# A change to a kernel

A Trainium2 kernel in Tile for eight cores. Each change is traced through the code before it is run; then its result is given, and at the end why.

## The inputs

From the reference program:

~~~python
kernel_name = 'mk_xattn_ffn_d1_seqx_r4_939086'
~~~

The reference program's inputs, by name, type and shape, before any split over the cores:

~~~text
x: bfloat16 [16, 128, 256]
ctx_1024: bfloat16 [16, 128, 256]
L0_xattn_w_q: bfloat16 [256, 256]
L0_xattn_w_kv: bfloat16 [256, 32]
L0_xattn_w_concat: bfloat16 [256, 256]
L0_ffn_attn_nw: bfloat16 [256]
L0_ffn_attn_nb: bfloat16 [256]
L0_ffn_wg: bfloat16 [256, 8]
L0_ffn_inter_w: bfloat16 [8, 256, 1024]
L0_ffn_inter_b: bfloat16 [8, 1024]
L0_ffn_output_w: bfloat16 [8, 1024, 256]
L0_ffn_output_b: bfloat16 [8, 256]
L0_ffn_res_inter_w: bfloat16 [256, 1024]
L0_ffn_res_inter_b: bfloat16 [1024]
L0_ffn_res_output_w: bfloat16 [1024, 256]
L0_ffn_res_output_b: bfloat16 [256]
L0_ffn_res_coef: bfloat16 [256, 2]
~~~

## The kernel

This version passes the check below. Lines that stand in the diff are not repeated here, as marked.

~~~python
import concourse.bass as bass
from concourse import mybir
F32 = mybir.dt.float32
BF = mybir.dt.bfloat16
FP = mybir.dt.float16
U32 = mybir.dt.uint32
AF = mybir.ActivationFunctionType
ALU = mybir.AluOpType
AX = mybir.AxisListType
EIGHT = ("core_a", "core_b", "hbm")
def input_shard_spec():
    return {
        "x": (EIGHT, None, None),
        "ctx_1024": (EIGHT, None, None),
        "L0_ffn_inter_w": (EIGHT, None, None),
        "L0_ffn_inter_b": (EIGHT, None),
        "L0_ffn_output_w": (EIGHT, None, None),
        "L0_ffn_output_b": (EIGHT, None),
    }
def kernel(tc, ins, outs):
    nc = tc.nc
    v, s, g, pe = nc.vector, nc.scalar, nc.gpsimd, nc.tensor
    out = outs[0]
    from contextlib import ExitStack
# ... lines 25 to 33 stand in the diff
        wq_raw = ct([128, 2, 256], BF, "wq_raw")
        wkv = ct([128, 2, 32], BF, "wkv")
        wc = ct([128, 2, 256], BF, "wc")
        gb16 = ct([128, 2, 2], BF, "gb16")
        wgc16 = ct([128, 2, 10], BF, "wgc16")
        rw1 = ct([128, 2, 1024], BF, "rw1")
        rw2 = ct([128, 8, 256], BF, "rw2")
        ew1 = ct([128, 2, 1024], BF, "ew1")
        ew2 = ct([128, 8, 256], BF, "ew2")
        rb1 = ct([4, 2, 128], BF, "rb1")
        eb1 = ct([4, 2, 128], BF, "eb1")
        rb2 = ct([1, 256], BF, "rb2")
# ... lines 46 to 52 stand in the diff
        nc.sync.dma_start(out=gb16[:, 0, :], in_=ins["L0_ffn_attn_nw"].rearrange("(k p) -> p k", p=128))
        nc.sync.dma_start(out=wgc16[:, :, 0:8], in_=ins["L0_ffn_wg"].rearrange("(k p) f -> p k f", p=128))
        nc.sync.dma_start(out=wgc16[:, :, 8:10], in_=ins["L0_ffn_res_coef"].rearrange("(k p) f -> p k f", p=128))
        nc.sync.dma_start(out=gb16[:, 1, :], in_=ins["L0_ffn_attn_nb"].rearrange("(k p) -> p k", p=128))
        nc.sync.dma_start(out=rw1[:], in_=ins["L0_ffn_res_inter_w"].rearrange("(k p) f -> p k f", p=128))
        nc.sync.dma_start(out=rb1[:], in_=ins["L0_ffn_res_inter_b"].rearrange("(a c p) -> c a p", a=2, p=128))
        nc.sync.dma_start(out=eb1[:], in_=ins["L0_ffn_inter_b"].rearrange("o (a c p) -> (o c) a p", a=2, p=128))
        nc.sync.dma_start(out=ew1[:], in_=ins["L0_ffn_inter_w"][0].rearrange("(k p) f -> p k f", p=128))
        nc.sync.dma_start(out=ew2[:], in_=ins["L0_ffn_output_w"][0].rearrange("(k p) f -> p k f", p=128))
# ... lines 62 to 71 stand in the diff
        vaug = ct([128, 2, 17], FP, "vaug")
        v.memset(wkr[:], 0.0)
        v.memset(wqp[:], 0.0)
        v.memset(vaug[:], 1.0)
        v.memset(negm[:], 0.0)
# ... lines 77 to 108 stand in the diff
        m_all = ct([128, 8, 16], BF, "m_all")
        eo_my = [ct([128, 256], FP, f"eo_my{h}") for h in range(2)]
        eo_all = [ct([128, 8, 256], FP, f"eo_all{h}") for h in range(2)]
        o_my = [ct([128, 256], BF, f"o_my{b}") for b in range(2)]
        o_all = [ct([128, 8, 256], BF, f"o_all{b}") for b in range(2)]
        cc = st.enter_context(
            tc.collective(
                replica_groups=[list(range(8))],
                shared_outs=[t[:] for t in (*y_all, m_all, *eo_all, *o_all)],
                sems=7,
            )
        )
        nsem = [0]
        def gather(dst, src):
            sem = cc.sems[nsem[0]]
            nsem[0] += 1
# ... lines 125 to 227 stand in the diff
            o3 = B[4 * b][:, 0:272].rearrange("p (h d) -> p h d", d=17)
            v.reciprocal(rd[:, b], o3[:, :, 16])
            v.tensor_tensor(o[:, b], o3[:, :, 0:16], rd[:, b].unsqueeze(2).to_broadcast([128, 16, 16]), op=ALU.mult)
        x1 = [B[2][:, 0:256], B[6][:, 0:256]]
        raw = [B[3][:, 0:10], B[7][:, 0:10]]
        def own_part(b):
            MM(x1[b], lhsT=idb[:], rhs=x_sb[:, b], start=True, stop=False)
            for k in range(2):
# ... lines 236 to 250 stand in the diff
        s1 = ct([128, 2], F32, "s1")
        nm = ct([128, 2], F32, "nm")
# ... lines 253 to 293 stand in the diff
            for k in range(2):
                MM(B[0][:, 256 * k + 128 * b : 256 * k + 128 * b + 128], lhsT=y_my[b][:, 128 * k : 128 * k + 128], rhs=idb[:], start=True, stop=True)
        d = ct([128, 2, 10], F32, "d")
        cm = ct([128, 2], F32, "cm")
# ... lines 298 to 407 stand in the diff
        for b in range(2):
            for e in range(8):
                MM(cps[b], lhsT=cw[2 * e][:, 128 * b : 128 * b + 128], rhs=eo_all[0][:, e, :], start=e == 0, stop=False)
        o4 = out.rearrange("(r b) p f -> b p r f", b=2)
        for b in range(2):
            for e in range(8):
                MM(cps[b], lhsT=cw[2 * e + 1][:, 128 * b : 128 * b + 128], rhs=eo_all[1][:, e, :], start=False, stop=e == 7)
            v.scalar_tensor_tensor(o_my[b][:], cps[b], w1[:, b : b + 1], base[:, b], op0=ALU.mult, op1=ALU.add)
            gather(o_all[b], o_my[b])
            nc.sync.dma_start(out=o4[b], in_=o_all[b][:])
~~~

## The check

Each version is built for the chip and then run in the instruction-level simulator with its race detector on. The run must end, and the outputs must be finite and agree with the reference within bounds. A version can fail by a data race, a semaphore race, a deadlock, NaN or inf, wrong values, a read of memory that it has not written, or a refusal by the build. The simulator fills memory that was never written with NaN and refuses most reads of bytes that still belong to an earlier tile. Tile gives a tile its slot at its first write; tiles of one tag take their slots in the order in which the code first writes them, while other ready work may be reordered; a deadlock over slots is found when the kernel is built. The race detector takes semaphore waits and drains, with what follows from them, as order. Queue order serves between TensorE's matmuls and transposes, except in the row-tile case below; on another engine it does not order a compute instruction's write after an earlier compute instruction's read, whatever the distance. It also counts as data races, when nothing orders them, two engines on one PSUM bank and 32-partition quadrant, reads included; two matmuls from different row tiles of one tiling mode into one bank and quadrant; and two Pool instructions in which different Q7 cores both read or both write the same 16 partitions, the cores being counted from each operand's start partition. A wait on an engine's compute instruction covers its earlier compute instructions. Most reads of SBUF or PSUM bytes last written under another tensor's name are refused, padding included.

## Change 1, to the kernel above

~~~diff
--- before.py
+++ after.py
@@ -25,9 +25,11 @@
     with ExitStack() as st:
         cst = st.enter_context(tc.sbuf_pool(name="cst", bufs=1))
         psp = st.enter_context(tc.psum_pool(name="psp", bufs=1))
+        st.enter_context(tc.manual_schedule(engines={mybir.EngineType.PE, mybir.EngineType.Activation, mybir.EngineType.DVE, mybir.EngineType.Pool}))
         def ct(shape, dt, name):
             return cst.tile(shape, dt, name=name)
-        B = [psp.tile([128, 512], F32, name=f"B{i}") for i in range(8)]
+        BB = [psp.tile([128, 1024], F32, name=f"BB{i}") for i in range(4)]
+        B = [BB[i // 2][:, 512 * (i % 2) : 512 * (i % 2) + 512] for i in range(8)]
         MM = pe.matmul
         x_sb = ct([128, 2, 256], BF, "x_sb")
         c_sb = ct([128, 2, 256], BF, "c_sb")
@@ -46,7 +48,7 @@
         eb2 = ct([1, 256], BF, "eb2")
         nc.sync.dma_start(out=x_sb[:], in_=ins["x"].rearrange("b p f -> p b f"))
         s.dma_start(out=c_sb[:], in_=ins["ctx_1024"].rearrange("b p f -> p b f"))
-        g.dma_start(out=wkv[:], in_=ins["L0_xattn_w_kv"].rearrange("(k p) f -> p k f", p=128))
+        nc.sync.dma_start(out=wkv[:], in_=ins["L0_xattn_w_kv"].rearrange("(k p) f -> p k f", p=128))
         nc.sync.dma_start(out=wq_raw[:], in_=ins["L0_xattn_w_q"].rearrange("(k p) f -> p k f", p=128))
         tc.keep_in_program_order(s.preload_act_table_set("natural_log_exp_and_others"))
         nc.sync.dma_start(out=wc[:], in_=ins["L0_xattn_w_concat"].rearrange("(k p) f -> p k f", p=128))
@@ -62,10 +64,16 @@
         nc.sync.dma_start(out=rw2[:], in_=ins["L0_ffn_res_output_w"].rearrange("(k p) f -> p k f", p=128))
         nc.sync.dma_start(out=rb2[:], in_=ins["L0_ffn_res_output_b"].rearrange("(o f) -> o f", o=1))
         nc.sync.dma_start(out=eb2[:], in_=ins["L0_ffn_output_b"][:, :])
-        pid = v.partition_id()
         idb = ct([128, 128], BF, "idb")
         g.memset(idb[:], 1.0)
         g.affine_select(out=idb[:], in_=idb[:], pattern=[[-1, 128]], compare_op=ALU.is_equal, fill=0.0, base=0, channel_multiplier=1)
+        ones_b = ct([128, 256], BF, "ones_b")
+        v.memset(ones_b[:], 1.0)
+        pid = v.partition_id()
+        def warm(n, bank):
+            for _ in range(n):
+                MM(B[bank][:, 0:256], lhsT=ones_b[:, 0:128], rhs=ones_b[:], start=True, stop=True)
+        warm(8, 7)
         wqp = ct([128, 2, 16, 32], BF, "wqp")
         wkr = ct([128, 2, 4, 32], BF, "wkr")
         negm = ct([128, 2, 4, 32], FP, "negm")
@@ -77,32 +85,11 @@
         eps = ct([128, 2], F32, "eps")
         v.memset(eps[:, 0:1], 1e-5)
         v.memset(eps[:, 1:2], 1e-17)
-        ones_f = ct([128, 128], F32, "ones_f")
-        v.memset(ones_f[:], 1.0)
-        ones_b = ct([128, 128], BF, "ones_b")
-        v.memset(ones_b[:], 1.0)
         esel = ct([128, 4, 128], FP, "esel")
         g.memset(esel[:], 1.0)
         for j in range(4):
             blk = esel[32 * j : 32 * j + 32]
             g.affine_select(out=blk, in_=blk, pattern=[[-1, 4], [0, 128]], compare_op=ALU.is_equal, fill=0.0, base=0, channel_multiplier=1)
-        tri = ct([128, 128], BF, "tri")
-        g.memset(tri[:], 1.0)
-        g.affine_select(out=tri[:], in_=tri[:], pattern=[[1, 128]], compare_op=ALU.is_gt, fill=0.0, base=0, channel_multiplier=-1)
-        cpre = ct([128, 16, 8], BF, "cpre")
-        qi = ct([128, 16, 8], mybir.dt.int32, "qi")
-        qf = ct([128, 16, 8], F32, "qf")
-        g.iota(qi[:], pattern=[[8, 16], [1, 8]], base=1024, channel_multiplier=-1)
-        v.tensor_single_scalar(qi[:], qi[:], 7, op=ALU.bitwise_and)
-        v.tensor_copy(qf[:], qi[:])
-        g.affine_select(out=qf[:], in_=qf[:], pattern=[[8, 16], [0, 8]], compare_op=ALU.is_gt, fill=1.0, base=0, channel_multiplier=-1)
-        g.tensor_single_scalar(cpre[:], qf[:], 0.0, op=ALU.is_equal)
-        iota8 = ct([128, 8], U32, "iota8")
-        g.iota(iota8[:], pattern=[[1, 8]], base=0, channel_multiplier=0)
-        iotas = ct([128, 256], FP, "iotas")
-        g.iota(iotas[:], pattern=[[-1, 256]], base=512, channel_multiplier=0, allow_small_or_imprecise_dtypes=True)
-        iotak = ct([128, 16], F32, "iotak")
-        g.iota(iotak[:], pattern=[[128, 16]], base=0, channel_multiplier=1, allow_small_or_imprecise_dtypes=True)
         y_my = [ct([128, 256], FP, f"y_my{b}") for b in range(2)]
         y_all = [ct([128, 8, 256], FP, f"y_all{b}") for b in range(2)]
         m_my = ct([128, 16], BF, "m_my")
@@ -125,103 +112,105 @@
             inc = cc.remote_dma_broadcast_einops(dst[:], src[:], remote_sem=sem, repeat="R p f -> S p R f")
             cc.wait_inc(sem, inc, acquire=[dst[:]])
         cT = ct([128, 2, 2, 128], BF, "cT")
-        for b in range(2):
-            for k in range(2):
-                MM(B[0][:, 256 * k + 128 * b : 256 * k + 128 * b + 128], lhsT=c_sb[:, b, 128 * k : 128 * k + 128], rhs=idb[:], start=True, stop=True)
-        v.tensor_copy(wkr[:, :, :, 0:16], wkv[:, :, 0:16].unsqueeze(2).to_broadcast([128, 2, 4, 16]))
         bs = ct([128, 2, 6], F32, "bs")
         mv = ct([128, 2, 2], F32, "mv")
         rs = ct([128, 2], F32, "rs")
         xn = ct([128, 2, 256], FP, "xn")
         xnT = ct([128, 2, 2, 128], FP, "xnT")
         qT = ct([128, 2, 512], FP, "qT")
+        kT = ct([128, 256], FP, "kT")
+        wcT = ct([128, 2, 2, 128], BF, "wcT")
+        xrT = ct([128, 2, 2, 128], BF, "xrT")
+        for b in range(2):
+            for k in range(2):
+                MM(B[0][:, 256 * k + 128 * b : 256 * k + 128 * b + 128], lhsT=c_sb[:, b, 128 * k : 128 * k + 128], rhs=idb[:], start=True, stop=True)
+        warm(2, 7)
         for b in range(2):
             v.bn_stats(bs[:, b], x_sb[:, b])
             v.bn_aggr(mv[:, b], bs[:, b])
             s.activation(rs[:, b : b + 1], mv[:, b, 1:2], AF.Ln, bias=eps[:, 0:1])
             s.activation(rs[:, b : b + 1], rs[:, b : b + 1], AF.Exp, scale=-0.5)
-        s.copy(cT[:].rearrange("p k b f -> p (k b f)"), B[0][:])
-        v.tensor_single_scalar(wqp[:].rearrange("p k h d -> p (k h) d")[:, :, 0:16], wq_raw[:].rearrange("p k (h d) -> p (k h) d", d=16), 0.25, op=ALU.mult)
-        for b in range(2):
+        def normed(b):
             v.tensor_scalar(xn[:, b], x_sb[:, b], mv[:, b, 0:1], rs[:, b : b + 1], op0=ALU.subtract, op1=ALU.mult)
             for k in range(2):
-                MM(B[1][:, 256 * b + 128 * k : 256 * b + 128 * k + 128], lhsT=xn[:, b, 128 * k : 128 * k + 128], rhs=idb[:], start=True, stop=True)
-        for k in range(2):
-            MM(B[3][:, 0:256], lhsT=wkr[:, k].rearrange("p a b -> p (a b)"), rhs=cT[:, k].rearrange("p b f -> p (b f)"), start=k == 0, stop=k == 1)
-        for b in range(2):
-            for k in range(2):
-                MM(B[3][:, 256 + 16 * b : 272 + 16 * b], lhsT=cT[:, k, b], rhs=wkv[:, k, 16:32], start=k == 0, stop=k == 1)
-        kT = ct([128, 256], FP, "kT")
-        s.copy(xnT[:, 0].rearrange("p k f -> p (k f)"), B[1][:, 0:256])
-        s.copy(kT[:], B[3][:, 0:256])
-        v.tensor_copy(vaug[:, :, 0:16], B[3][:, 256:288].rearrange("p (b d) -> p b d", b=2))
-        v.tensor_copy(xnT[:, 1].rearrange("p k f -> p (k f)"), B[1][:, 256:512])
-        for b in range(2):
+                MM(B[1 + b][:, 128 * k : 128 * k + 128], lhsT=xn[:, b, 128 * k : 128 * k + 128], rhs=idb[:], start=True, stop=True)
+        def queries(b):
             for gi in range(4):
                 for k in range(2):
                     MM(B[4 + b][:, 128 * gi : 128 * gi + 128], lhsT=wqp[:, k, 4 * gi : 4 * gi + 4].rearrange("p a b -> p (a b)"), rhs=xnT[:, b, k], start=k == 0, stop=k == 1)
-            s.copy(qT[:, b], B[4 + b][:])
-        def scores(b, js):
-            for gi in range(4):
-                for j in js:
-                    MM(B[4 * b + j][:, 128 * gi : 128 * gi + 128], lhsT=qT[32 * j : 32 * j + 16, b, 128 * gi : 128 * gi + 128], rhs=kT[32 * j : 32 * j + 16, 128 * b : 128 * b + 128], start=True, stop=True)
-        wt = ct([128, 2, 20], F32, "wt")
-        wsp = ct([128, 2, 2, 10], FP, "wsp")
-        wwsp = ct([128, 2, 2, 10], FP, "wwsp")
-        wcT = ct([128, 2, 2, 128], BF, "wcT")
-        xrT = ct([128, 2, 2, 128], BF, "xrT")
-        gb = ct([128, 2, 2], F32, "gb")
-        v.tensor_copy(gb[:], gb16[:])
-        gw, nb = gb[:, 0, :], gb[:, 1, :]
-        cmb = ct([128, 20], F32, "cmb")
-        for i in range(2):
-            v.tensor_tensor(wt[:, :, 10 * i : 10 * i + 10], wgc16[:], gb[:, i].unsqueeze(2).to_broadcast([128, 2, 10]), op=ALU.mult)
+        normed(0)
+        s.copy(cT[:].rearrange("p k b f -> p (k b f)"), B[0])
+        s.copy(xnT[:, 0].rearrange("p k f -> p (k f)"), B[1][:, 0:256])
+        v.tensor_copy(wkr[:, :, :, 0:16], wkv[:, :, 0:16].unsqueeze(2).to_broadcast([128, 2, 4, 16]))
+        normed(1)
+        v.tensor_single_scalar(wqp[:].rearrange("p k h d -> p (k h) d")[:, :, 0:16], wq_raw[:].rearrange("p k (h d) -> p (k h) d", d=16), 0.25, op=ALU.mult)
+        v.tensor_copy(xnT[:, 1].rearrange("p k f -> p (k f)"), B[2][:, 0:256])
         for k in range(2):
-            MM(B[2][:, 0:20], lhsT=ones_f[:], rhs=wt[:, k], start=k == 0, stop=k == 1)
-        for b in range(2):
-            for k in range(2):
-                MM(B[7][:, 256 * b + 128 * k : 256 * b + 128 * k + 128], lhsT=x_sb[:, b, 128 * k : 128 * k + 128], rhs=idb[:], start=True, stop=True)
+            MM(B[3][:, 0:256], lhsT=wkr[:, k].rearrange("p a b -> p (a b)"), rhs=cT[:, k].rearrange("p b f -> p (b f)"), start=k == 0, stop=k == 1)
+        s.copy(kT[:], B[3][:, 0:256])
+        queries(0)
+        s.copy(qT[:, 0, 0:256], B[4][:, 0:256])
+        v.tensor_copy(qT[:, 0, 256:512], B[4][:, 256:512])
         for kd in range(2):
             for kf in range(2):
                 MM(B[6][:, 256 * kf + 128 * kd : 256 * kf + 128 * kd + 128], lhsT=wc[:, kd, 128 * kf : 128 * kf + 128], rhs=idb[:], start=True, stop=True)
-        v.tensor_copy(cmb[:], B[2][:, 0:20])
+        def scores(b):
+            for gi in range(4):
+                for j in range(4):
+                    MM(B[4 * b + j][:, 128 * gi : 128 * gi + 128], lhsT=qT[32 * j : 32 * j + 16, b, 128 * gi : 128 * gi + 128], rhs=kT[32 * j : 32 * j + 16, 128 * b : 128 * b + 128], start=True, stop=True)
+        scores(0)
+        queries(1)
+        s.copy(qT[:, 1], B[5])
+        s.copy(wcT[:].rearrange("p a b f -> p (a b f)"), B[6])
+        for b in range(2):
+            for k in range(2):
+                MM(B[7][:, 256 * b + 128 * k : 256 * b + 128 * k + 128], lhsT=x_sb[:, b, 128 * k : 128 * k + 128], rhs=idb[:], start=True, stop=True)
+        for b in range(2):
+            for k in range(2):
+                MM(B[4][:, 16 * b : 16 * b + 16], lhsT=cT[:, k, b], rhs=wkv[:, k, 16:32], start=k == 0, stop=k == 1)
+        wt = ct([128, 2, 20], F32, "wt")
+        wth = ct([128, 2, 2, 20], FP, "wth")
         wcen = ct([128, 2, 10], F32, "wcen")
-        v.scalar_tensor_tensor(wcen[:], cmb[:, 0:10].unsqueeze(1).to_broadcast([128, 2, 10]), -1.0 / 256.0, wt[:, :, 0:10], op0=ALU.mult, op1=ALU.add)
-        v.tensor_copy(wsp[:, :, 0], wcen[:])
-        v.tensor_tensor(wsp[:, :, 1], wcen[:], wsp[:, :, 0], op=ALU.subtract)
-        s.copy(wcT[:].rearrange("p a b f -> p (a b f)"), B[6][:])
-        for kd in range(2):
-            for i in range(2):
-                for kf in range(2):
-                    MM(B[2][:, 32 + 10 * kd : 42 + 10 * kd], lhsT=wcT[:, kf, kd], rhs=wsp[:, kf, i], start=i == 0 and kf == 0, stop=i == 1 and kf == 1)
-        v.tensor_copy(wwsp[:, :, 0], B[2][:, 32:52].rearrange("p (k f) -> p k f", k=2))
-        v.tensor_tensor(wwsp[:, :, 1], B[2][:, 32:52].rearrange("p (k f) -> p k f", k=2), wwsp[:, :, 0], op=ALU.subtract)
-        s.copy(xrT[:].rearrange("p b k f -> p (b k f)"), B[7][:])
-        scores(0, (0, 1))
-        scores(0, (2, 3))
-        scores(1, (0, 1))
-        scores(1, (2, 3))
+        wsp = ct([128, 2, 2, 10], FP, "wsp")
+        wwsp = ct([128, 2, 2, 10], FP, "wwsp")
+        gb = ct([128, 2, 2], F32, "gb")
+        cmb = ct([128, 20], F32, "cmb")
+        gw, nb = gb[:, 0, :], gb[:, 1, :]
+        g.tensor_copy(gb[:], gb16[:])
+        for i in range(2):
+            g.tensor_tensor(wt[:, :, 10 * i : 10 * i + 10], wgc16[:], gb[:, i].unsqueeze(2).to_broadcast([128, 2, 10]), op=ALU.mult)
+        g.tensor_copy(wth[:, :, 0], wt[:])
+        g.tensor_tensor(wth[:, :, 1], wt[:], wth[:, :, 0], op=ALU.subtract)
         mT = ct([128, 2, 128], FP, "mT")
         P = ct([128, 2, 4, 512], FP, "P")
         o = ct([128, 2, 16, 16], FP, "o")
         rd = ct([128, 2, 16], F32, "rd")
         oT = ct([128, 2, 2, 128], FP, "oT")
-        def maxima(b, js):
-            for j in js:
-                v.tensor_reduce(negm[:, b, j, 0:4], B[4 * b + j][:].rearrange("p (g k) -> p g k", g=4), axis=AX.X, op=ALU.max, negate=True)
-        def shifted(b, js):
-            lo, hi = 32 * js[0], 32 * js[-1] + 32
-            MM(B[4 * b + js[0]][lo:hi, 0:128], lhsT=negm[:, b, js[0] : js[-1] + 1].rearrange("p a b -> p (a b)"), rhs=idb[:], start=True, stop=True)
-            s.copy(mT[lo:hi, b], B[4 * b + js[0]][lo:hi, 0:128])
+        def maxima(b, j, n):
+            bank = BB[2 * b + j // 2]
+            lo = 512 * (j % 2)
+            if n == 1:
+                v.tensor_reduce(negm[:, b, j, 0:4], bank[:, lo : lo + 512].rearrange("p (g k) -> p g k", g=4), axis=AX.X, op=ALU.max, negate=True)
+            else:
+                v.tensor_reduce(negm[:, b, j : j + 2, 0:4], bank[:].rearrange("p (j g k) -> p j g k", j=2, g=4), axis=AX.X, op=ALU.max, negate=True)
+        def turned(b, j, n):
+            lo, hi = 32 * j, 32 * (j + n)
+            MM(B[4 * b + j][lo:hi, 0:128], lhsT=negm[:, b, j : j + n].rearrange("p a b -> p (a b)"), rhs=idb[:], start=True, stop=True)
+        def mcopy(eng, b, j, n):
+            lo, hi = 32 * j, 32 * (j + n)
+            (s.copy if eng is s else v.tensor_copy)(mT[lo:hi, b], B[4 * b + j][lo:hi, 0:128])
+        def shifted(b, j0, n):
             for gi in range(4):
-                for j in js:
+                for j in range(j0, j0 + n):
                     MM(B[4 * b + j][:, 128 * gi : 128 * gi + 128], lhsT=esel[32 * j : 32 * j + 4, gi, :], rhs=mT[32 * j : 32 * j + 4, b], start=gi == 0, stop=False)
-            for j in js:
-                MM(B[4 * b + j][:], lhsT=kT[32 * j : 32 * j + 16, 128 * b : 128 * b + 128], rhs=qT[32 * j : 32 * j + 16, b], start=False, stop=True)
-                s.activation(P[:, b, j], B[4 * b + j][:], AF.Exp)
-        def values(b, js):
+            for j in range(j0, j0 + n):
+                MM(B[4 * b + j], lhsT=kT[32 * j : 32 * j + 16, 128 * b : 128 * b + 128], rhs=qT[32 * j : 32 * j + 16, b], start=False, stop=True)
+        def exps(b, j, n):
+            lo = 512 * (j % 2)
+            s.activation(P[:, b, j : j + n].rearrange("p j f -> p (j f)"), BB[2 * b + j // 2][:, lo : lo + 512 * n], AF.Exp)
+        def values(b, j0, n):
             o3 = B[4 * b][:, 0:272].rearrange("p (h d) -> p h d", d=17)
-            for j in js:
+            for j in range(j0, j0 + n):
                 for gi in range(4):
                     MM(o3[:, 4 * gi + j, :], lhsT=P[:, b, j, 128 * gi : 128 * gi + 128], rhs=vaug[:, b], start=True, stop=True)
         def normalise(b):
@@ -236,15 +225,15 @@
                 for i in range(2):
                     MM(raw[b], lhsT=xrT[:, b, k], rhs=wsp[:, k, i], start=k == 0 and i == 0, stop=False)
         def attended(b):
-            ov = o[:, b].rearrange("p h d -> p (h d)")
-            for k in range(2):
-                MM(B[4 * b + 1][:, 128 * k : 128 * k + 128], lhsT=ov[:, 128 * k : 128 * k + 128], rhs=idb[:], start=True, stop=True)
-            s.copy(oT[:, b].rearrange("p k f -> p (k f)"), B[4 * b + 1][:, 0:256])
             for k in range(2):
                 MM(x1[b], lhsT=oT[:, b, k], rhs=wc[:, k, :], start=False, stop=k == 1)
             for k in range(2):
                 for i in range(2):
                     MM(raw[b], lhsT=oT[:, b, k], rhs=wwsp[:, k, i], start=False, stop=k == 1 and i == 1)
+        def turn_o(b):
+            ov = o[:, b].rearrange("p h d -> p (h d)")
+            for k in range(2):
+                MM(B[4 * b + 1][:, 128 * k : 128 * k + 128], lhsT=ov[:, 128 * k : 128 * k + 128], rhs=idb[:], start=True, stop=True)
         bs2 = ct([128, 2, 6], F32, "bs2")
         mv2 = ct([128, 2, 2], F32, "mv2")
         s12 = ct([128, 2], F32, "s12")
@@ -253,41 +242,115 @@
         L = ct([128, 2, 10], F32, "L")
         mx = ct([128, 2, 8], F32, "mx")
         ix = ct([128, 2, 8], U32, "ix")
-        def norm_gate(b):
+        def stats(b):
             v.bn_stats(bs2[:, b], x1[b])
             v.bn_aggr(mv2[:, b], bs2[:, b])
+        def inv_std(b):
             s.activation(s12[:, b : b + 1], mv2[:, b, 1:2], AF.Ln, bias=eps[:, 1:2], scale=1.0 + 1e-12)
             s.activation(s12[:, b : b + 1], s12[:, b : b + 1], AF.Exp, scale=-0.5)
+        def gate(b):
             v.scalar_tensor_tensor(nm[:, b : b + 1], mv2[:, b, 0:1], -1.0, s12[:, b : b + 1], op0=ALU.mult, op1=ALU.mult)
             v.scalar_tensor_tensor(L[:, b], raw[b], s12[:, b : b + 1], cmb[:, 10:20], op0=ALU.mult, op1=ALU.add)
             v.max(mx[:, b], L[:, b, 0:8])
             v.max_index(ix[:, b], mx[:, b], L[:, b, 0:8])
             v.tensor_tensor(m_my[:, 8 * b : 8 * b + 8], iota8[:], ix[:, b, 0:1].to_broadcast([128, 8]), op=ALU.is_equal)
+        def tokens(b):
             s.activation(y_my[b][:], x1[b], AF.Identity, bias=nm[:, b : b + 1], scale=s12[:, b : b + 1])
-        maxima(0, (0, 1))
-        shifted(0, (0, 1))
-        maxima(0, (2, 3))
-        shifted(0, (2, 3))
-        values(0, (0, 1))
+        maxima(0, 0, 1)
+        turned(0, 0, 1)
+        mcopy(s, 0, 0, 1)
+        shifted(0, 0, 1)
+        maxima(0, 1, 1)
+        s.copy(xrT[:].rearrange("p b k f -> p (b k f)"), B[7])
+        turned(0, 1, 1)
+        mcopy(s, 0, 1, 1)
+        for k in range(2):
+            for i in range(2):
+                MM(B[6][:, 0:20], lhsT=ones_b[:, 0:128], rhs=wth[:, k, i], start=k == 0 and i == 0, stop=k == 1 and i == 1)
+        shifted(0, 1, 1)
+        exps(0, 0, 1)
+        v.tensor_copy(vaug[:, :, 0:16], B[4][:, 0:32].rearrange("p (b d) -> p b d", b=2))
+        v.tensor_copy(cmb[:], B[6][:, 0:20])
+        g.scalar_tensor_tensor(wcen[:], cmb[:, 0:10].unsqueeze(1).to_broadcast([128, 2, 10]), -1.0 / 256.0, wt[:, :, 0:10], op0=ALU.mult, op1=ALU.add)
+        g.tensor_copy(wsp[:, :, 0], wcen[:])
+        g.tensor_tensor(wsp[:, :, 1], wcen[:], wsp[:, :, 0], op=ALU.subtract)
+        tri = ct([128, 128], BF, "tri")
+        g.memset(tri[:], 1.0)
+        g.affine_select(out=tri[:], in_=tri[:], pattern=[[1, 128]], compare_op=ALU.is_gt, fill=0.0, base=0, channel_multiplier=-1)
+        cpre = ct([128, 16, 8], BF, "cpre")
+        qi = ct([128, 16, 8], mybir.dt.int32, "qi")
+        qf = ct([128, 16, 8], F32, "qf")
+        g.iota(qi[:], pattern=[[8, 16], [1, 8]], base=1024, channel_multiplier=-1)
+        v.tensor_single_scalar(qi[:], qi[:], 7, op=ALU.bitwise_and)
+        v.tensor_copy(qf[:], qi[:])
+        g.affine_select(out=qf[:], in_=qf[:], pattern=[[8, 16], [0, 8]], compare_op=ALU.is_gt, fill=1.0, base=0, channel_multiplier=-1)
+        g.tensor_single_scalar(cpre[:], qf[:], 0.0, op=ALU.is_equal)
+        iota8 = ct([128, 8], U32, "iota8")
+        g.iota(iota8[:], pattern=[[1, 8]], base=0, channel_multiplier=0)
+        iotas = ct([128, 256], FP, "iotas")
+        g.iota(iotas[:], pattern=[[-1, 256]], base=512, channel_multiplier=0, allow_small_or_imprecise_dtypes=True)
+        iotak = ct([128, 16], F32, "iotak")
+        g.iota(iotak[:], pattern=[[128, 16]], base=0, channel_multiplier=1, allow_small_or_imprecise_dtypes=True)
+        warm(4, 5)
+        scores(1)
+        exps(0, 1, 1)
+        maxima(0, 2, 2)
+        turned(0, 2, 2)
+        mcopy(s, 0, 2, 2)
+        values(0, 0, 1)
+        shifted(0, 2, 2)
+        exps(0, 2, 2)
+        values(0, 1, 1)
+        for kd in range(2):
+            for i in range(2):
+                for kf in range(2):
+                    MM(B[1][:, 32 + 10 * kd : 42 + 10 * kd], lhsT=wcT[:, kf, kd], rhs=wsp[:, kf, i], start=i == 0 and kf == 0, stop=i == 1 and kf == 1)
+        warm(4, 1)
+        maxima(1, 0, 2)
+        turned(1, 0, 2)
+        mcopy(s, 1, 0, 2)
+        v.tensor_copy(wwsp[:, :, 0], B[1][:, 32:52].rearrange("p (k f) -> p k f", k=2))
+        v.tensor_tensor(wwsp[:, :, 1], B[1][:, 32:52].rearrange("p (k f) -> p k f", k=2), wwsp[:, :, 0], op=ALU.subtract)
+        shifted(1, 0, 2)
+        values(0, 2, 2)
         own_part(0)
-        maxima(1, (0, 1))
-        shifted(1, (0, 1))
-        values(0, (2, 3))
-        maxima(1, (2,))
-        shifted(1, (2,))
-        maxima(1, (3,))
-        shifted(1, (3,))
+        warm(3, 1)
+        maxima(1, 2, 1)
+        turned(1, 2, 1)
+        mcopy(s, 1, 2, 1)
+        exps(1, 0, 2)
+        shifted(1, 2, 1)
+        maxima(1, 3, 1)
+        turned(1, 3, 1)
+        mcopy(v, 1, 3, 1)
+        shifted(1, 3, 1)
+        warm(3, 1)
+        exps(1, 2, 1)
+        exps(1, 3, 1)
         normalise(0)
+        turn_o(0)
+        v.tensor_copy(oT[:, 0].rearrange("p k f -> p (k f)"), B[1][:, 0:256])
+        values(1, 0, 2)
+        values(1, 2, 1)
         attended(0)
-        values(1, (0, 1))
-        norm_gate(0)
+        stats(0)
+        inv_std(0)
+        values(1, 3, 1)
+        own_part(1)
+        warm(3, 0)
+        normalise(1)
+        turn_o(1)
+        s.copy(oT[:, 1].rearrange("p k f -> p (k f)"), B[5][:, 0:256])
+        gate(0)
+        tokens(0)
         gather(y_all[0], y_my[0])
-        values(1, (2, 3))
-        own_part(1)
-        normalise(1)
         attended(1)
-        norm_gate(1)
+        warm(4, 0)
+        stats(1)
+        inv_std(1)
+        gate(1)
         gather(m_all, m_my)
+        tokens(1)
         gather(y_all[1], y_my[1])
         aT = ct([128, 2, 2, 128], BF, "aT")
         for b in range(2):
@@ -298,110 +361,114 @@
         cs = ct([128, 2, 2], F32, "cs")
         w0 = ct([128, 2], F32, "w0")
         w1 = ct([128, 2], F32, "w1")
+        base = ct([128, 2, 256], F32, "base")
+        ms = ct([128, 2], F32, "ms")
+        for b in range(2):
+            s.activation(s1[:, b : b + 1], mv2[:, b, 1:2], AF.Ln, bias=eps[:, 0:1])
+        s.activation(s1[:], s1[:], AF.Exp, scale=-0.5)
         v.tensor_tensor(cm[:], L[:, :, 8], L[:, :, 9], op=ALU.max)
         v.tensor_tensor(d[:, :, 0:8], L[:, :, 0:8], mx[:, :, 0:1].to_broadcast([128, 2, 8]), op=ALU.subtract)
         v.tensor_tensor(d[:, :, 8:10], L[:, :, 8:10], cm[:].unsqueeze(2).to_broadcast([128, 2, 2]), op=ALU.subtract)
-        for b in range(2):
-            s.activation(s1[:, b : b + 1], mv2[:, b, 1:2], AF.Ln, bias=eps[:, 0:1])
-        s.activation(s1[:], s1[:], AF.Exp, scale=-0.5)
         s.activation(d[:], d[:], AF.Exp)
         tc.keep_in_program_order(s.preload_act_table_set("gelu_apprx_tanh_and_others"))
         for k in range(2):
             v.tensor_scalar(aT[:, k].rearrange("p b f -> p (b f)"), B[0][:, 256 * k : 256 * k + 256], gw[:, k : k + 1], nb[:, k : k + 1], op0=ALU.mult, op1=ALU.add)
-        base = ct([128, 2, 256], F32, "base")
-        ms = ct([128, 2], F32, "ms")
-        v.tensor_tensor(ms[:], mv2[:, :, 0], s1[:], op=ALU.mult)
+        v.scalar_tensor_tensor(ms[:], mv2[:, :, 0], -1.0, s1[:], op0=ALU.mult, op1=ALU.mult)
         v.tensor_scalar_add(s1[:], s1[:], 1.0)
-        for b in range(2):
-            v.tensor_scalar(base[:, b], x1[b], s1[:, b : b + 1], ms[:, b : b + 1], op0=ALU.mult, op1=ALU.subtract)
+        v.tensor_scalar(base[:, 0], x1[0], s1[:, 0:1], ms[:, 0:1], op0=ALU.mult, op1=ALU.add)
+        def hidden_bias(bias, banks):
+            for a in range(2):
+                MM(B[banks[a]], lhsT=bias[:, a], rhs=esel[0:4].rearrange("p a f -> p (a f)"), start=True, stop=False)
+        def hidden(wt1, x, banks, h, a):
+            for q in range(4):
+                ic = 4 * a + q
+                for k in range(2):
+                    MM(B[banks[a]][:, 128 * q : 128 * q + 128], lhsT=wt1[:, k, 128 * ic : 128 * ic + 128], rhs=x(k), start=False, stop=q == 3 and k == 1)
+            s.activation(h[:, 4 * a : 4 * a + 4].rearrange("p c f -> p (c f)"), B[banks[a]], AF.Gelu_apprx_tanh)
+        def second(dst, wt2, bias, h):
+            MM(dst, lhsT=ones_b[0:1, 0:128], rhs=bias[:], start=True, stop=False)
+            for ic in range(8):
+                MM(dst, lhsT=h[:, ic], rhs=wt2[:, ic, :], start=False, stop=ic == 7)
+        hr = [ct([128, 8, 128], BF, f"hr{b}") for b in range(2)]
+        he = [ct([128, 8, 128], BF, f"he{b}") for b in range(2)]
+        hidden_bias(rb1, (1, 3))
+        hidden_bias(rb1, (4, 5))
+        hidden(rw1, lambda k: aT[:, k, 0], (1, 3), hr[0], 0)
+        mf = m_all[:].rearrange("p r f -> p (r f)")
+        MM(B[7][:, 128:256], lhsT=mf, rhs=ones_b[:, 0:128], start=True, stop=True)
+        totb = ct([128, 128], BF, "totb")
+        v.tensor_copy(totb[:], B[7][:, 128:256])
+        s.activation(base[:, 1], x1[1], AF.Identity, bias=ms[:, 1:2], scale=s1[:, 1:2])
+        MM(B[7][:, 0:128], lhsT=tri[:], rhs=mf, start=True, stop=False)
+        MM(B[7][:, 0:128], lhsT=totb[:], rhs=cpre[:].rearrange("p c e -> p (c e)"), start=False, stop=True)
+        loc = B[7][:, 0:128].rearrange("p (c e) -> p c e", e=8)
+        key = ct([128, 16], F32, "key")
+        v.scalar_tensor_tensor(key[:].unsqueeze(2), m_all[:].rearrange("p r (b e) -> p (r b) e", e=8)[:, :, bass.ds(pid, 1)], 512.0, loc[:, :, bass.ds(pid, 1)], op0=ALU.mult, op1=ALU.subtract)
+        locs = ct([128, 16, 8], F32, "locs")
+        s.copy(locs[:].rearrange("p c e -> p (c e)"), B[7][:, 0:128])
+        oh = [ct([128, 256], FP, f"oh{c}") for c in range(16)]
+        order = [2 * r for r in range(8)] + [2 * r + 1 for r in range(8)]
+        for n, c in enumerate(order):
+            (g if n >= 14 else v).tensor_scalar(oh[c][:], iotas[:], key[:, c : c + 1], None, op0=ALU.is_equal)
+        hidden(rw1, lambda k: aT[:, k, 0], (1, 3), hr[0], 1)
+        for a in range(2):
+            hidden(rw1, lambda k: aT[:, k, 1], (4, 5), hr[1], a)
+        dT = [ct([128, 2, 128], BF, f"dT{h}") for h in range(2)]
+        dps = [(B[0][:, 0:128], B[2][:, 0:128]), (B[6][:, 0:128], B[7][:, 0:128])]
+        def dispatch(h):
+            for n, c in enumerate(order):
+                r, b = divmod(c, 2)
+                for k in range(2):
+                    MM(dps[h][k], lhsT=y_all[b][:, r, 128 * k : 128 * k + 128], rhs=oh[c][:, 128 * h : 128 * h + 128], start=n == 0, stop=n == 15)
+        eops = [B[2][:, 0:256], B[6][:, 0:256]]
+        dispatch(0)
+        v.tensor_scalar(dT[0][:, 0, :], dps[0][0], gw[:, 0:1], nb[:, 0:1], op0=ALU.mult, op1=ALU.add)
+        s.activation(dT[0][:, 1, :], dps[0][1], AF.Identity, bias=nb[:, 1:2], scale=gw[:, 1:2])
+        hidden_bias(eb1, (1, 3))
+        dispatch(1)
+        for a in range(2):
+            hidden(ew1, lambda k: dT[0][:, k], (1, 3), he[0], a)
+        gj = ct([128, 2, 8], F32, "gj")
+        gs = ct([128, 2], F32, "gs")
+        gi_ = ct([128, 2], F32, "gi_")
+        ov_ = ct([128, 2], F32, "ov_")
+        dg = ct([128, 2, 128], FP, "dg")
+        gbc = ct([128, 256], FP, "gbc")
+        v.tensor_tensor(gj[:], locs[:, bass.ds(2 * pid, 2), :], m_my[:].rearrange("p (b e) -> p b e", b=2), op=ALU.mult)
+        v.tensor_reduce(gs[:], gj[:], axis=AX.X, op=ALU.add)
+        v.tensor_scalar(ov_[:], gs[:], 256.0, 8192.0, op0=ALU.is_ge, op1=ALU.mult)
+        v.tensor_copy(gi_[:], ix[:, :, 0])
+        v.scalar_tensor_tensor(gs[:], gi_[:], 256.0, gs[:], op0=ALU.mult, op1=ALU.add)
+        v.tensor_tensor(gs[:], gs[:], ov_[:], op=ALU.add)
+        for b in range(2):
+            v.tensor_scalar(dg[:, b], idb[:], gs[:, b : b + 1], None, op0=ALU.mult)
+        for k in range(2):
+            v.tensor_scalar(dT[1][:, k, :], dps[1][k], gw[:, k : k + 1], nb[:, k : k + 1], op0=ALU.mult, op1=ALU.add)
+        MM(B[0][:, 256:512], lhsT=ones_b[:, 0:128], rhs=dg[:].rearrange("p b f -> p (b f)"), start=True, stop=True)
+        v.tensor_copy(gbc[:], B[0][:, 256:512])
+        cw = [ct([128, 256], FP, f"cw{k}") for k in range(16)]
+        def weights(ks):
+            for k in ks:
+                v.tensor_scalar(cw[k][:], gbc[:], iotak[:, k : k + 1], None, op0=ALU.is_equal)
+        hidden_bias(eb1, (4, 5))
+        hidden(ew1, lambda k: dT[1][:, k], (4, 5), he[1], 0)
+        second(eops[0], ew2, eb2, he[0])
+        s.copy(eo_my[0][:], eops[0])
+        gather(eo_all[0], eo_my[0])
+        hidden(ew1, lambda k: dT[1][:, k], (4, 5), he[1], 1)
+        weights(range(0, 16, 2))
+        second(eops[1], ew2, eb2, he[1])
+        v.tensor_copy(eo_my[1][:], eops[1])
+        gather(eo_all[1], eo_my[1])
         v.tensor_reduce(cs[:, :, 0], d[:, :, 0:8], axis=AX.X, op=ALU.add)
         v.tensor_reduce(cs[:, :, 1], d[:, :, 8:10], axis=AX.X, op=ALU.add)
         v.reciprocal(cs[:], cs[:])
         v.tensor_tensor(w0[:], d[:, :, 8], cs[:, :, 1], op=ALU.mult)
         v.tensor_tensor(w1[:], d[:, :, 9], cs[:, :, 1], op=ALU.mult)
         v.tensor_tensor(w1[:], w1[:], cs[:, :, 0], op=ALU.mult)
-        def hidden_bias(bias, banks):
-            for a in range(2):
-                MM(B[banks[a]][:], lhsT=bias[:, a], rhs=esel[0:4].rearrange("p a f -> p (a f)"), start=True, stop=False)
-        def hidden(wt1, x, banks, h):
-            for a in range(2):
-                for q in range(4):
-                    ic = 4 * a + q
-                    for k in range(2):
-                        MM(B[banks[a]][:, 128 * q : 128 * q + 128], lhsT=wt1[:, k, 128 * ic : 128 * ic + 128], rhs=x(k), start=False, stop=q == 3 and k == 1)
-                s.activation(h[:, 4 * a : 4 * a + 4].rearrange("p c f -> p (c f)"), B[banks[a]][:], AF.Gelu_apprx_tanh)
-        def second(dst, wt2, bias, h):
-            MM(dst, lhsT=ones_b[0:1, :], rhs=bias[:], start=True, stop=False)
-            for ic in range(8):
-                MM(dst, lhsT=h[:, ic], rhs=wt2[:, ic, :], start=False, stop=ic == 7)
-        hr = [ct([128, 8, 128], BF, f"hr{b}") for b in range(2)]
-        he = [ct([128, 8, 128], BF, f"he{b}") for b in range(2)]
-        hidden_bias(rb1, (1, 3))
-        hidden(rw1, lambda k: aT[:, k, 0], (1, 3), hr[0])
-        mf = m_all[:].rearrange("p r f -> p (r f)")
-        MM(B[7][:, 128:256], lhsT=mf, rhs=ones_b[:], start=True, stop=True)
-        totb = ct([128, 128], BF, "totb")
-        v.tensor_copy(totb[:], B[7][:, 128:256])
-        MM(B[7][:, 0:128], lhsT=tri[:], rhs=mf, start=True, stop=False)
-        MM(B[7][:, 0:128], lhsT=totb[:], rhs=cpre[:].rearrange("p c e -> p (c e)"), start=False, stop=True)
-        loc = B[7][:, 0:128].rearrange("p (c e) -> p c e", e=8)
-        key = ct([128, 16], F32, "key")
-        v.scalar_tensor_tensor(key[:].unsqueeze(2), m_all[:].rearrange("p r (b e) -> p (r b) e", e=8)[:, :, bass.ds(pid, 1)], 512.0, loc[:, :, bass.ds(pid, 1)], op0=ALU.mult, op1=ALU.subtract)
-        oh = [ct([128, 256], FP, f"oh{c}") for c in range(16)]
-        order = [2 * r for r in range(8)] + [2 * r + 1 for r in range(8)]
-        for n, c in enumerate(order):
-            (g if n >= 14 else v).tensor_scalar(oh[c][:], iotas[:], key[:, c : c + 1], None, op0=ALU.is_equal)
-        hidden_bias(rb1, (4, 5))
-        hidden(rw1, lambda k: aT[:, k, 1], (4, 5), hr[1])
-        dT = [ct([128, 2, 128], BF, f"dT{h}") for h in range(2)]
-        dps = [(B[0][:, 0:128], B[2][:, 0:128]), (B[6][:, 0:128], B[7][:, 384:512])]
-        def dispatch(h):
-            for n, c in enumerate(order):
-                r, b = divmod(c, 2)
-                for k in range(2):
-                    MM(dps[h][k], lhsT=y_all[b][:, r, 128 * k : 128 * k + 128], rhs=oh[c][:, 128 * h : 128 * h + 128], start=n == 0, stop=n == 15)
-        eops = [B[0][:, 256:512], B[2][:, 256:512]]
-        dispatch(0)
-        v.tensor_scalar(dT[0][:, 0, :], dps[0][0], gw[:, 0:1], nb[:, 0:1], op0=ALU.mult, op1=ALU.add)
-        s.activation(dT[0][:, 1, :], dps[0][1], AF.Identity, bias=nb[:, 1:2], scale=gw[:, 1:2])
-        hidden_bias(eb1, (1, 3))
-        hidden(ew1, lambda k: dT[0][:, k], (1, 3), he[0])
-        gj = ct([128, 2, 8], F32, "gj")
-        gs = ct([128, 2], F32, "gs")
-        gi_ = ct([128, 2], F32, "gi_")
-        ov_ = ct([128, 2], F32, "ov_")
-        v.tensor_tensor(gj[:], loc[:, bass.ds(2 * pid, 2), :], m_my[:].rearrange("p (b e) -> p b e", b=2), op=ALU.mult)
-        v.tensor_reduce(gs[:], gj[:], axis=AX.X, op=ALU.add)
-        v.tensor_scalar(ov_[:], gs[:], 256.0, 8192.0, op0=ALU.is_ge, op1=ALU.mult)
-        v.tensor_copy(gi_[:], ix[:, :, 0])
-        v.scalar_tensor_tensor(gs[:], gi_[:], 256.0, gs[:], op0=ALU.mult, op1=ALU.add)
-        v.tensor_tensor(gs[:], gs[:], ov_[:], op=ALU.add)
-        dg = ct([128, 2, 128], FP, "dg")
-        for b in range(2):
-            v.tensor_scalar(dg[:, b], idb[:], gs[:, b : b + 1], None, op0=ALU.mult)
-        MM(B[6][:, 256:512], lhsT=ones_b[:], rhs=dg[:].rearrange("p b f -> p (b f)"), start=True, stop=True)
-        gbc = ct([128, 256], FP, "gbc")
-        v.tensor_copy(gbc[:], B[6][:, 256:512])
-        cw = [ct([128, 256], FP, f"cw{k}") for k in range(16)]
-        def weights(ks):
-            for k in ks:
-                v.tensor_scalar(cw[k][:], gbc[:], iotak[:, k : k + 1], None, op0=ALU.is_equal)
-        dispatch(1)
-        weights(range(0, 8, 2))
-        for k in range(2):
-            v.tensor_scalar(dT[1][:, k, :], dps[1][k], gw[:, k : k + 1], nb[:, k : k + 1], op0=ALU.mult, op1=ALU.add)
-        second(eops[0], ew2, eb2, he[0])
-        s.copy(eo_my[0][:], eops[0])
-        gather(eo_all[0], eo_my[0])
-        hidden_bias(eb1, (4, 5))
-        hidden(ew1, lambda k: dT[1][:, k], (4, 5), he[1])
-        weights(range(8, 16, 2))
         weights(range(1, 16, 2))
-        second(eops[1], ew2, eb2, he[1])
-        v.tensor_copy(eo_my[1][:], eops[1])
-        gather(eo_all[1], eo_my[1])
-        for b in range(2):
-            dst = B[3][:, 256 * b : 256 * b + 256]
+        for b in range(2):
+            dst = (B[7], B[0])[b][:, 0:256]
             second(dst, rw2, rb2, hr[b])
             v.scalar_tensor_tensor(base[:, b], dst, w0[:, b : b + 1], base[:, b], op0=ALU.mult, op1=ALU.add)
         cps = [B[1][:, 0:256], B[4][:, 0:256]]
~~~

### Trace

1. The diff, hunk by hunk.
 - Hunk 1 adds `tc.manual_schedule` for PE, Activation, DVE and Pool, and replaces eight one-bank tiles by four two-bank tiles `BB`, with `B[i]` now a 512-column view.
 - Hunk 2 moves the `wkv` load from Pool's queue to SP.
 - Hunk 3 adds `ones_b` [128, 256], moves `pid`, and adds `warm(n, bank)`, called as `warm(8, 7)`.
 - Hunk 4 removes `ones_f` and moves `tri`, `cpre`, `iota8`, `iotas` and `iotak` later.
 - Hunk 5 reorders normalisation, queries, scores and the gate-weight preparation. `cmb` moves to `B[6]`, V to `B[4]`, and `wt` is split into fp16 `wth`. `maxima`, `turned`, `mcopy`, `shifted` and `exps` become separate helpers.
 - Hunk 6 splits `attended` into `turn_o` and `attended`.
 - Hunk 7 writes out the interleaved attention schedule with `warm` calls on banks 5, 1 and 0, and puts the `wwsp` product in `B[1][:, 32:52]`.
 - Hunk 8 reorders the FFN, adds `locs`, and moves `dps`, `eops` and the `rw2` destinations.

2. Allocation. Each `BB` tile is 1024 fp32 = 4096 bytes = two banks, and four of them make eight banks, which is all of PSUM. `B[3]` is `BB[1][:, 512:1024]`, the second bank. Every matmul output lies inside one 512-column view `B[i]`, so each stays in one bank. `maxima(..., 2)` and `exps(0, 2, 2)` read 1024 columns across two banks; the Trainium skill states for trn2 that one instruction may read several PSUM banks. SBUF growth is a few KiB at most (`locs`, `wth`, a wider `ones_b`, less `ones_f`), so no sum is needed.

3. Does the fixed order leave an operand unwritten at its first read? `iota8` is filled by Pool before `gate(0)`. `tri`, `cpre`, `iotas` and `iotak` are filled before the FFN. `esel` is filled before the first `shifted`, and `negm` is zeroed before the first `maxima`. `ones_b` is set before `warm(8, 7)`. `vaug`'s first 16 columns come from `B[4][:, 0:32]` before `values(0, 0, 1)`. All are written under their own names.

4. Pool operands. `g.scalar_tensor_tensor(wcen[:], cmb[:, 0:10]...` reads `cmb` and `wt`, both SBUF; `cmb` is evacuated from `B[6]` by VectorE first. No Pool operand is in PSUM. The Trainium skill does not say whether that opcode is refused on Pool, so nothing printed indicts it.

5. Row tiles in attention. `turned(0, 0, 1)` writes `B[0][0:32, 0:128]`, `turned(0, 2, 2)` writes `B[2][64:128]`, and `turned(1, 3, 1)` writes `B[7][96:128]`. Each has K = 128. `shifted` for j uses rows 32j to 32j+4, then rows 32j to 32j+16, and writes only bank 4b+j. For b = 1, j = 2 that is bank 6 from row tile 64. In attention one bank never receives two row tiles of that mode. The widths also match: 32 columns for n = 1 and 64 for n = 2.

6. Bank reuse up to `scores(1)`. `B[4]` holds queries 0, copied to `qT[:, 0]`; then V at columns 0 to 31, copied to `vaug`; then scores of b = 1. `B[5]` is copied to `qT[:, 1]` before `warm(4, 5)` overwrites columns 0 to 255. `B[6]` holds the transposed `wc`, copied to `wcT`, then the `cmb` sums, copied before `scores(1)`. `B[7]` is copied to `xrT` before it too. Each of these contents is consumed before being overwritten.

7. Does any `warm` overwrite live data? Its body is `MM(B[bank][:, 0:256], lhsT=ones_b[:, 0:128], rhs=ones_b[:], start=True, stop=True)`. It writes 256 columns, each element being a sum of 128 ones, 128.0.
 - `warm(8, 7)` and `warm(2, 7)` precede the x transposes into `B[7]`.
 - `warm(3, 1)`, called twice later, comes before `turn_o(0)` writes `B[1]`.
 - `warm(3, 0)` follows `normalise(0)`, which read `B[0]`; `warm(4, 0)` precedes the y transposes.
 - `warm(4, 1)` stands directly after the loop with `MM(B[1][:, 32 + 10 * kd : 42 + 10 * kd], lhsT=wcT[:, kf, kd], ...)`. For kd = 0 that writes columns 32 to 41, for kd = 1 columns 42 to 51. The read, `v.tensor_copy(wwsp[:, :, 0], B[1][:, 32:52]...)`, comes only after `warm(4, 1)`, `maxima(1, 0, 2)`, `turned(1, 0, 2)` and `mcopy(s, 1, 0, 2)`.

8. Following that. Columns 32 to 51 lie inside 0 to 255. The skill's PSUM page has a `first_mm` matmul overwrite data, and matmuls complete in program order, so the product is lost. Tile orders the copy after the latest writer, which is the fourth warm matmul, so this is no race. `wwsp[:, :, 0]` becomes 128.0 everywhere, exact in fp16, and `wwsp[:, :, 1]` becomes 128 − 128 = 0.

9. Does the damage cancel? `attended(b)` adds `oT` times `wwsp` to `raw[b]`. With a constant matrix every one of the ten columns gains 128 times the sum of that token's attention features. That shift is common to all ten, so softmax and argmax do not see it. What is missing is the real term, attention times `wc` times the centred gate weights. The logits therefore rest on x alone, while `x1` still includes attention. The chosen expert, the queue positions and the coefficients `w0` and `w1` change for tokens where that term matters. Values stay finite. The hi/lo split of `wwsp` shows that small logit errors were guarded against, and here the whole term goes.

10. Remaining FFN reuse. `x1[0]` in `B[2]` is read into `base` before `dispatch(0)`. `x1[1]` in `B[6]`, and `loc` in `B[7]` (through `key` and `locs`), are read before `dispatch(1)`. `eops[0]` in `B[2]` and `eops[1]` in `B[6]` are written after `dT` has taken the dispatch sums. `gbc`'s source, `B[0][:, 256:512]`, follows `aT`. These hold.

11. Weighing. The overwritten gate product is certain on every schedule, since program order on TensorE and the later VectorE copy fix it. No race, unwritten read or cycle was found ahead of it. The one doubt is whether the attention share of the logits exceeds the bounds; lost routing decisions make that likely. The forecast is finite, wrong outputs.

Verdict before the run: it gives wrong values (chance of passing: 7 in 100).

### Result

The version was refused by the build.

~~~text
ValueError: I-323: Engine Pool is invalid for TensorScalarPtr instruction. Must be DVE. A scalar_tensor_tensor runs only on the Vector engine (DVE), and the compiler refuses the program. Use nc.vector.scalar_tensor_tensor
~~~

## Trying a fix

The message names Pool as an invalid engine for TensorScalarPtr, which must run on DVE; a scalar_tensor_tensor is that instruction. Change 1 turned `v.scalar_tensor_tensor(wcen[:], ...)` into `g.scalar_tensor_tensor(wcen[:], ...)`, the only printed call of this kind on `g`. Step 4 left that opcode open. The repair can issue it from `v`; Pool can keep the copies and subtraction around it. A second fault waits behind the refusal, found in steps 7 to 9: `warm(4, 1)` overwrites columns 0 to 255 of `B[1]`, hence the product in columns 32 to 51, before `wwsp` reads it. Placing this call ahead of the product keeps all four warm matmuls. The two `warm(3, 1)` calls stand after both reads and before `turn_o(0)`, so they need no change.

~~~diff
--- before.py
+++ after.py
@@ -272,5 +272,5 @@
         v.tensor_copy(vaug[:, :, 0:16], B[4][:, 0:32].rearrange("p (b d) -> p b d", b=2))
         v.tensor_copy(cmb[:], B[6][:, 0:20])
-        g.scalar_tensor_tensor(wcen[:], cmb[:, 0:10].unsqueeze(1).to_broadcast([128, 2, 10]), -1.0 / 256.0, wt[:, :, 0:10], op0=ALU.mult, op1=ALU.add)
+        v.scalar_tensor_tensor(wcen[:], cmb[:, 0:10].unsqueeze(1).to_broadcast([128, 2, 10]), -1.0 / 256.0, wt[:, :, 0:10], op0=ALU.mult, op1=ALU.add)
         g.tensor_copy(wsp[:, :, 0], wcen[:])
         g.tensor_tensor(wsp[:, :, 1], wcen[:], wsp[:, :, 0], op=ALU.subtract)
@@ -302,9 +302,9 @@
         exps(0, 2, 2)
         values(0, 1, 1)
+        warm(4, 1)
         for kd in range(2):
             for i in range(2):
                 for kf in range(2):
                     MM(B[1][:, 32 + 10 * kd : 42 + 10 * kd], lhsT=wcT[:, kf, kd], rhs=wsp[:, kf, i], start=i == 0 and kf == 0, stop=i == 1 and kf == 1)
-        warm(4, 1)
         maxima(1, 0, 2)
         turned(1, 0, 2)
~~~

VectorE accepts the instruction, and its operands `cmb` and `wt` are both in SBUF. In the fixed order it follows the `cmb` copy, whose matmuls already needed `wt`, so no new cycle arises. The moved warm matmuls follow the `exps(0, 1, 1)` read of `B[1]`, and the product then overwrites their sums and survives until both reads. No tile or count grows. The remaining risk is another refusal or race in the large rewrite that the build error hid. Chance of passing: 82 in 100.

The patched version passed the check.

The pass confirms that the build accepts the call from `v` and that no further fault of the kind checked stood behind the refusal; the patched version was not run on a chip. Both hunks ran together, so the move of `warm(4, 1)` is not proven by the run alone. The patch cures both faults and gives up only the placing of one call on Pool.

## Why change 1 failed

The message states the rule that decides the case: a `scalar_tensor_tensor` runs only on the Vector engine, wherever its operands lie. Before the change the `wcen` call was issued from `v`, and that protected it.

The second fault has its own rule: a matmul with `start=True` replaces what its columns hold, so a filler matmul must stay off columns whose result is still to be read.

The trace in hindsight. Step 4 went wrong. It had the fatal call in hand, checked that its operands lie in SBUF, and then left the opcode open. The engine was changed from `v` to `g` without the instruction being established as legal there. The print gave a hint: every printed `scalar_tensor_tensor` of the version before the change is on `v`, while its Pool arithmetic is `g.tensor_single_scalar` and `g.tensor_scalar`. That marks the call as new for its engine, though the rule itself comes from the message.

Steps 7 to 9 named a second fault, which follows from the code but was never run by itself, since the failing version was not built. The patched version no longer has it. Step 11 ranked this runtime fault without the build being cleared first. Two smaller slips change nothing in the result: step 9 says that the logits rest on x alone, but `L` still scales `raw` by `s12`, which comes from `x1`; and step 1 puts the move of `cmb` to `B[6]` in hunk 5, while the matmuls into `B[6][:, 0:20]` and the copy stand in hunk 7.

To carry over. When a change moves an instruction from `v` to `g`, check the opcode's legality on Pool as well as its operands' memory; by this message a `scalar_tensor_tensor` is refused there.
